# A change to a kernel

A Trainium2 kernel in raw Bass for eight cores. Each change is traced through the code before it is run; then its result is given, and at the end why.

## The inputs

From the reference program:

~~~python
kernel_name = 'mk_macaron_d1_jaxref_1024_852b52'
def setup_inputs(seed: int = 0):
    np.random.seed(seed)
    _w = jnp.asarray
    def _L0_attn_setup():
        import jax, jax.numpy as jnp
        import numpy as np
        N_HEAD = 16
        LATENT = 32
        def _rotate_half(x):
            xe = x[..., ::2]
            xo = x[..., 1::2]
            return jnp.stack((-xo, xe), axis=-1).reshape(x.shape)
        def _rope_tables(T, latent_dim, dtype):
            inv_freq = 1.0 / 10000.0 ** (jnp.arange(0, latent_dim, 2, dtype=jnp.float32) / latent_dim)
            t = jnp.arange(T, dtype=jnp.float32)
            freqs = jnp.outer(t, inv_freq)
            cos = jnp.repeat(jnp.cos(freqs), 2, axis=-1)[:, :latent_dim]
            sin = jnp.repeat(jnp.sin(freqs), 2, axis=-1)[:, :latent_dim]
            return (cos.astype(dtype), sin.astype(dtype))
        key = jax.random.key(seed)
        ks = jax.random.split(key, 14)
        C = 1024
        hd = C // N_HEAD
        L = LATENT
        s = 0.02
        return {'x': jax.random.normal(ks[0], (4, 2048, C), jnp.float32), 'c_attn_w': jax.random.normal(ks[1], (3 * C, C), jnp.float32) * s, 'c_attn_b': jnp.zeros((3 * C,), jnp.float32), 'q2l_w': jax.random.normal(ks[2], (L, hd), jnp.float32) * s, 'q2l_b': jnp.zeros((L,), jnp.float32), 'kv2l_w': jax.random.normal(ks[3], (L, hd), jnp.float32) * s, 'kv2l_b': jnp.zeros((L,), jnp.float32), 'l2o_w': jax.random.normal(ks[4], (hd, L), jnp.float32) * s, 'l2o_b': jnp.zeros((hd,), jnp.float32), 'wqk_w': jax.random.normal(ks[5], (L, L), jnp.float32) * s, 'wqk_b': jnp.zeros((L,), jnp.float32), 'cproj_w': jax.random.normal(ks[6], (C, C), jnp.float32) * s, 'cproj_b': jnp.zeros((C,), jnp.float32)}
    _L0_attn_in = _L0_attn_setup()
    def _L0_ffn_setup():
        import jax, jax.numpy as jnp
        import numpy as np
        R = 64
        key = jax.random.key(seed)
        k1, k2, k3 = jax.random.split(key, 3)
        B, S, D_IN, D_OUT = (8, 4096, 1024, 1024)
        x = jax.random.normal(k1, (B, S, D_IN), dtype=jnp.float32)
        weight = jax.random.normal(k2, (D_OUT, D_IN), dtype=jnp.float32) * (1.0 / np.sqrt(D_IN))
        disha = jax.random.normal(k3, (R, D_OUT), dtype=jnp.float32) * 0.01
        return {'x': x, 'weight': weight, 'disha': disha}
    _L0_ffn_in = _L0_ffn_setup()
    _d = {
        "L0_attn_x": _L0_attn_in["x"],
        "L0_attn_c_attn_w": _L0_attn_in["c_attn_w"],
        "L0_attn_c_attn_b": _L0_attn_in["c_attn_b"],
        "L0_attn_q2l_w": _L0_attn_in["q2l_w"],
        "L0_attn_q2l_b": _L0_attn_in["q2l_b"],
        "L0_attn_kv2l_w": _L0_attn_in["kv2l_w"],
        "L0_attn_kv2l_b": _L0_attn_in["kv2l_b"],
        "L0_attn_l2o_w": _L0_attn_in["l2o_w"],
        "L0_attn_l2o_b": _L0_attn_in["l2o_b"],
        "L0_attn_wqk_w": _L0_attn_in["wqk_w"],
        "L0_attn_wqk_b": _L0_attn_in["wqk_b"],
        "L0_attn_cproj_w": _L0_attn_in["cproj_w"],
        "L0_attn_cproj_b": _L0_attn_in["cproj_b"],
        "L0_ffn_weight": _L0_ffn_in["weight"],
        "L0_ffn_disha": _L0_ffn_in["disha"],
    }
    _x0 = _d["L0_attn_x"]
    _d["L0_attn_x"] = jax.random.normal(jax.random.fold_in(jax.random.key(seed), 1), (32, 2048, 1024), dtype=_x0.dtype)
    del _x0
    return _d
~~~

## The kernel

This version passes the check below. Parts that the changes do not touch are left out, as marked.

~~~python
import math
import numpy as np
import ml_dtypes
import contextlib
import concourse.bass as bass
import concourse.mybir as mybir
from concourse.bass_utils import run_bass_kernel_spmd
F32 = mybir.dt.float32
BF16 = mybir.dt.bfloat16
AF = mybir.ActivationFunctionType
ALU = mybir.AluOpType
AX = mybir.AxisListType
BF = ml_dtypes.bfloat16
N_CORES = 8
D = 1024
LAT = 32
T = 512
NXA = 6
NXC = 6
NX = NXA + NXC
NKV = 5
ISQL = 1.0 / math.sqrt(LAT)
EPS = 1e-5
class Counts:
# ... lines 25 to 30 left out
    def up(self, sem, key, by=1):
        self.total[sem] = self.total.get(sem, 0) + by
        self.marks[sem, key] = self.total[sem]
        return self.sems[sem], by
    def at(self, sem, key):
        return 1 if self.known is None else self.known.marks[sem, key]
    def wait_ge(self, eng, who, sem, key):
        v = self.at(sem, key)
        if self.known is not None and self.seen.get((who, sem), 0) < v:
            self.seen[who, sem] = v
            eng.wait_ge(self.sems[sem], v)
def _host_consts(seq):
# ... lines 43 to 56 left out
        headsum[32 * r:32 * r + 32, r] = 1.0
    pick = np.zeros((128, 128), np.float32)
    pick[0] = 1.0
    pick[32] = 1.0
    consts = np.concatenate([causal, ident, swap, np.ones((128, 128), np.float32), pick, headsum], axis=1)
# ... lines 62 to 68 stand in the diff
    _lay_down(bpc, seq, counted)
    final = Counts(counted)
    return _lay_down(bpc, seq, final)
def _ahead(n, ns):
    o = [("F1", 0, 0), ("F1", 0, 1), ("st2", 0), ("F1", 1, 0), ("F1", 1, 1),
         ("ap2", 0), ("st2", 1), ("F1", 2, 0), ("T2", 0), ("F1", 2, 1), ("ap2", 1),
         ("st2", 2), ("F1", 3, 0), ("T2", 1), ("F1", 3, 1), ("ap2", 2), ("st2", 3)]
# ... lines 76 to 85 stand in the diff
              ("QK", 5), ("R", 4), ("NQ",), ("QK", 6), ("R", 5), ("QK", 7), ("R", 6), ("V", 1), ("R", 7), ("V", 2),
              ("NK",), ("V", 3), ("MB",)]
    o = [(k[0], n) + k[1:] for k in o]
    if n == 0:
        o = [("st1", 0, j) for j in range(4)] + o + [("st1", 1, j) for j in range(4) if ns > 1]
    elif n + 1 < ns:
        for j, before in enumerate([("QK", n, 2), ("QK", n, 4), ("QK", n, 6), ("V", n, 1)]):
            o.insert(o.index(before), ("st1", n + 1, j))
    return o
def _behind(n):
    o = [("CP", 0, 0), ("CP", 0, 1), ("st3", 0), ("CP", 1, 0), ("CP", 1, 1), ("ap3", 0), ("st3", 1),
         ("CP", 2, 0), ("T3", 0), ("CP", 2, 1), ("ap3", 1), ("st3", 2), ("F2", 0, 0), ("T3", 1), ("F2", 0, 1),
# ... lines 98 to 107 stand in the diff
        n = PARTS.get(k[0], 1)
        out += [("part", k, p, n) for p in range(n - 1)] + [k]
    return out
def _tensor(k):
    u = k[1] if k[0] == "part" else k
    return TENSOR.get(u[0], 0) / PARTS.get(u[0], 1)
# ... lines 114 to 135 left out
    t = s % nt
    late = [] if t == 0 else [s - 2, s - 1] if t == nt - 1 else [s - 2]
    return [n for n in late if n >= 0]
def _plan(s, bpc, seq):
# ... lines 140 to 145 stand in the diff
    t = s % nt
    n = 4 * t + 4
    wide = [0.85 + 1.71 * (1 - max(0, c - 4 * t) / 4) for c in range(n)] * 4
    total, span = sum(map(_cost, fill)), sum(wide)
    pace = 0.98 if behind else 0.94
# ... lines 151 to 161 left out
    for c in range(4 * n):
# ... lines 163 to 175 left out
        if c == 0:
            o.insert(o.index(("S", s, 1)) + 1, ("mask", s, 0))
# ... lines 178 to 182 left out
def _lay_down(bpc, seq, K):
    NT = seq // T
    NS = bpc * NT
# ... lines 186 to 192 left out
    d_wattn = dram("w_attn", [3 * D, D])
    d_cpT = dram("cprojT", [D, D])
    d_cpb = dram("cproj_b", [1, D])
    d_ffnT = dram("ffnT", [D, D])
    d_disha2 = dram("disha2", [128, D])
    NSM = 256 + 192 + 256 + 48 + 8
    d_smalls = dram("smalls", [128, NSM])
# ... lines 200 to 204 left out
    def sb(name, shape, dt):
        return st.enter_context(nc.sbuf_tensor(name, shape, dt))
# ... lines 207 to 210 left out
    cp_w = sb("cp_w", [128, 4 * 1024], BF16)
    c_eff = sb("c_eff", [64, 1024], BF16)
    x_sb = sb("x_sb", [128, NX * 1024], F32)
# ... lines 214 to 216 left out
    lnT3 = sb("lnT3", [128, 2 * 1024], BF16)
    u_sb = sb("u_sb", [128, 2 * T], BF16)
    w_sb = sb("w_sb", [128, 2 * T], BF16)
    sq_sb = sb("sq_sb", [128, 4 * T], BF16)
    q_sb = sb("q_sb", [128, 2 * 4 * T], BF16)
    k_sb = sb("k_sb", [128, NKV * 4 * T], BF16)
    v_sb = sb("v_sb", [128, NKV * 4 * T], BF16)
    PT = sb("PT", [128, 2 * 4 * T], BF16)
    y_sb = sb("y_sb", [128, 3 * 4 * T], BF16)
    r_sb = sb("r_sb", [128, T], F32)
    yraw = sb("yraw", [128, T], F32)
# ... lines 228 to 230 left out
    smalls = sb("smalls_bf", [128, NSM], BF16)
# ... lines 232 to 234 left out
    bv4 = sb("bv4", [128, 4], BF16)
# ... lines 236 to 249 left out
    PS = st.enter_context(nc.psum_tensor("PS", [128, 4096], F32))
    PSB = PS.bitcast(BF16)
    causal, ident, swap = consts[:, 0:128], consts[:, 128:256], consts[:, 256:384]
    ones, pick, headsum = consts[:, 384:512], consts[:, 512:640], consts[:, 640:672]
    ROPE = ((smalls[:, 0:128], smalls[:, 128:256]), (ident, swap))
    bd_q, bd_kv, bd_l2o = smalls[:, 256:320], smalls[:, 320:384], smalls[:, 384:448]
    q2lT4, kv2lT4 = smalls[0:64, 448:576], smalls[0:64, 576:704]
    ba48, l2ob8 = smalls[0:64, 704:752], smalls[:, 752:760]
    me3 = me_w.ap().rearrange("p (d o) -> p d o", d=8)
    wqk3 = wqk_w.ap().rearrange("p (d o) -> p d o", d=8)
    wv3 = wv_w.ap().rearrange("p (d o) -> p d o", d=8)
    xT3 = xT_sb.ap().rearrange("p (d t) -> p d t", d=8)
    lnT2_3 = lnT2.ap().rearrange("p (d t) -> p d t", d=8)
    lnT3_4 = lnT3.ap().rearrange("p (b d t) -> p b d t", b=2, d=8)
    y4 = y_sb.ap().rearrange("p (b g t) -> p b g t", b=3, g=4)
# ... lines 265 to 271 stand in the diff
        s = i % NXA
        return x_sb[:, 1024 * s + lo:1024 * s + hi]
    def xc(i, lo=0, hi=1024):
        s = NXA + i % NXC
        return x_sb[:, 1024 * s + lo:1024 * s + hi]
    for s in SEMS:
        K.sems[s] = st.enter_context(nc.semaphore(s))
    plan = [k for s in range(-1, NS + 1) for k in _plan(s, bpc, seq)]
    CHUNKS = [(k[1], k[2]) for k in plan if k[0] == "PV"]
    chunk_no = {k: i for i, k in enumerate(CHUNKS)}
    APPLY = [k for k in plan if k[0] in ("ap2", "ap3")]
    apply_no = {k: i for i, k in enumerate(APPLY)}
# ... lines 284 to 286 left out
    def copier(what, n):
        s = step_of[what, n, 0]
        return ("act", "act_done") if s < 0 or s >= NS or s % NT < 2 else ("dve", "dve_done")
    def emptied(k):
# ... lines 291 to 308 stand in the diff
            b, t = divmod(n, NT)
            return b, slice(T * t + 128 * j, T * t + 128 * j + 128)
        def load_x(i):
            b, rows = part(i)
            sy.dma_start(out=xa(i), in_=d_x[b, rows, :]).then_inc(*K.up("xin%d" % (i % NXA), i, 16))
        def load_rope(n):
# ... lines 315 to 329 stand in the diff
        sy.dma_start(out=r_sb[:, 0:NSM - 512], in_=d_smalls[:, 512:NSM]).then_inc(*K.up("small_in", 0, 16))
        sy.dma_start(out=bias3[:], in_=d_bias3).then_inc(*K.up("small_in", 0, 16))
        for c in range(8):
            sy.dma_start(out=x_sb[:, 1024 * (3 + c):1024 * (4 + c)],
                         in_=d_ffnT[128 * c:128 * c + 128, :]).then_inc(*K.up("me_in%d" % c, 0, 16))
        for i in range(3):
            load_x(i)
# ... lines 337 to 351 stand in the diff
        def next_x(i):
            if i + NXA < NSUB:
                K.wait_ge(sy, "sync", "out%d" % (i % NXA), i)
                K.wait_ge(sy, "sync", "dve_done", ("ap2", i // 4, i % 4))
                load_x(i + NXA)
        def load_x1(i):
            s = NXA + i % NXC
# ... lines 359 to 365 stand in the diff
            b, rows = part(i)
            K.wait_ge(sy, "sync", "dve_done", ("ev", "F2", i // 4, i % 4, 1))
            sy.dma_start(out=d_out[b, rows, :], in_=xc(i)).then_inc(*K.up("out%d" % (NXA + i % NXC), i, 16))
        for k in plan:
            if k[0] == "F1" and k[3] == 1:
# ... lines 371 to 376 left out
            elif k[0] == "F2" and k[3] == 1:
# ... lines 378 to 381 left out
            elif k[0] == "QK" and k[2] == 7 and k[1] + 1 < NS:
                K.wait_ge(sy, "sync", "dve_done", ("ev", "QK", k[1], 7))
                load_rope(k[1] + 1)
        for j in range(min(NXC, NSUB)):
            K.marks["out%d" % (NXA + j), "last"] = K.total["out%d" % (NXA + j)]
            K.wait_ge(sy, "sync", "out%d" % (NXA + j), "last")
    def pool_prog(pool):
        pool.memset(mhalf[:], -0.5).then_inc(*K.up("pool_done", "const"))
        pool.memset(phalf[:], 0.5).then_inc(*K.up("pool_done", "const"))
        def load_xT(n):
            b, t = divmod(n, NT)
            if n > 0:
                K.wait_ge(pool, "pool", "pe_done", ("F1", n - 1, 3, 1))
# ... lines 395 to 398 left out
        def rstd(what, n, j):
# ... lines 400 to 402 left out
            pool.tensor_scalar(vv[:, i:i + 1], mv[:, 2 * i + 1:2 * i + 2], f, f * EPS, ALU.mult,
                               ALU.add).then_inc(*K.up("pool_done", ("vv", what, n, j)))
# ... lines 405 to 407 left out
        def square(n, m):
            K.wait_ge(pool, "pool", "act_done", ("ev", "R", n, m))
            if m >= 4:
                K.wait_ge(pool, "pool", "pe_done", ("NQ", n))
            elif n > 0:
                K.wait_ge(pool, "pool", "pe_done", ("NK", n - 1))
            src = qk_dst(n, m)
            pool.tensor_tensor(sq_sb[:, T * (m % 4):T * (m % 4) + T], src, src, ALU.mult).then_inc(
                *K.up("pool_done", ("sq", n, m)))
        def bound(n):
            K.wait_ge(pool, "pool", "dve_done", ("ev", "MB", n))
            pool.tensor_tensor(mroot[:], mx[:], phalf[:], ALU.pow).then_inc(*K.up("pool_done", ("mroot", n)))
            K.wait_ge(pool, "pool", "pool_done", ("mroot", n))
            if n >= 2:
# ... lines 422 to 431 stand in the diff
                bound(k[1])
            elif k[0] == "F1" and k[2:] == (3, 1) and k[1] + 1 < NS:
                load_xT(k[1] + 1)
    def qk_dst(n, m):
        if m < 4:
            return q_sb[:, 2048 * (n % 2) + T * m:2048 * (n % 2) + T * m + T]
        return k_sb[:, 2048 * (n % NKV) + T * (m - 4):2048 * (n % NKV) + T * (m - 4) + T]
    def pe_prog(pe):
        def share(k, p, n):
            return range(8 * p // n, 8 * (p + 1) // n), start_unit(k) if p == 0 else dense(k)
        def start_unit(k):
            u = unit_no[k]
            if u >= 2:
                K.wait_ge(pe, "pe", *emptied(UNITS[u - 2]))
            return dense(k)
        def f1(n, j, h, p=3, of=4):
            ds, bk = share(("F1", n, j, h), p, of)
            K.wait_ge(pe, "pe", "xt_in", n)
            for d in ds:
                if n == 0:
                    K.wait_ge(pe, "pe", "dve_done", ("me", d))
                mm = pe.matmul(bank(bk), xT3[:, d, 128 * j:128 * j + 128],
                               me_w[:, 1024 * d + 512 * h:1024 * d + 512 * h + 512],
                               start=(d == 0), stop=(d == 7))
            if p == of - 1:
                mm.then_inc(*K.up("pe_done", ("F1", n, j, h)))
        def turn(what, n, j):
            bk = start_unit((what, n, j))
# ... lines 460 to 462 left out
            for d in range(8):
                mm = pe.transpose(PSB4[:, bk, d, :], ln_sb[:, 1024 * p + 128 * d:1024 * p + 128 * d + 128], ident)
            mm.then_inc(*K.up("pe_done", (what, n, j)))
        def qk(n, m, p=3, of=4):
            ds, bk = share(("QK", n, m), p, of)
# ... lines 468 to 475 stand in the diff
            if p == of - 1:
                mm.then_inc(*K.up("pe_done", ("QK", n, m)))
        def rope(n, m):
            bk = start_unit(("R", n, m))
            K.wait_ge(pe, "pe", "dve_done", ("ev", "QK", n, m))
            for i, src in enumerate((u_sb, w_sb)):
                mm = pe.matmul(bank(bk), ROPE[m // 4][i], src[:, T * (m % 2):T * (m % 2) + T],
                               start=(i == 0), stop=(i == 1))
            mm.then_inc(*K.up("pe_done", ("R", n, m)))
        def norms(what, n):
            bk = start_unit((what, n))
            K.wait_ge(pe, "pe", "pool_done", ("sq", n, 3 if what == "NQ" else 7))
            for g in range(4):
                mm = pe.matmul(PS[32 * g:32 * g + 32, 512 * bk:512 * bk + 512], headsum,
                               sq_sb[:, T * g:T * g + T], start=True, stop=True, tile_position=(0, 32 * g))
            mm.then_inc(*K.up("pe_done", (what, n)))
        def spread(n):
            bk = start_unit(("MB", n))
            K.wait_ge(pe, "pe", "dve_done", ("diag", n))
            pe.matmul(bank(bk, 128), ones, diag[:], start=True, stop=True).then_inc(*K.up("pe_done", ("MB", n)))
        def value(n, j, p=3, of=4):
# ... lines 497 to 504 stand in the diff
            if p == of - 1:
                mm.then_inc(*K.up("pe_done", ("V", n, j)))
        def project(n, j, h, p=1, of=2):
            gs, bk = ((0, 1) if p == 0 else (2, 3)), start_unit(("CP", n, j, h)) if p == 0 else dense(("CP", n, j, h))
            K.wait_ge(pe, "pe", "dve_done", ("y", n, 3))
            if p == 0:
                pe.matmul(bank(bk), pick[0:64, :], c_eff[:, 512 * h:512 * h + 512], start=True, stop=False)
            for g in gs:
                mm = pe.matmul(bank(bk), y4[:, n % 3, g, 128 * j:128 * j + 128],
                               cp_w[:, 1024 * g + 512 * h:1024 * g + 512 * h + 512], start=False, stop=(g == 3))
            if p == of - 1:
                mm.then_inc(*K.up("pe_done", ("CP", n, j, h)))
        def f2(n, j, h, p=3, of=4):
            ds, bk = share(("F2", n, j, h), p, of)
            K.wait_ge(pe, "pe", *emptied(("T3", n, j)))
            for d in ds:
                mm = pe.matmul(bank(bk), lnT3_4[:, j % 2, d, :],
                               me_w[:, 1024 * d + 512 * h:1024 * d + 512 * h + 512],
                               start=(d == 0), stop=(d == 7))
            if p == of - 1:
                mm.then_inc(*K.up("pe_done", ("F2", n, j, h)))
        def scores(n, i):
            t = n % NT
            g, c = divmod(i, nchunk(n))
# ... lines 529 to 531 left out
            if i == 0:
                K.wait_ge(pe, "pe", "act_done", ("ev", "R", n, 7))
            if e > 0:
                K.wait_ge(pe, "pe", "act_done", ("exp",) + CHUNKS[e - 1])
            for r in range(4):
                mm = pe.matmul(PS[:, 512 * r + off:512 * r + 512],
                               k_sb[32 * r:32 * r + 32, 2048 * kt + T * g + 128 * (c % 4):
                                    2048 * kt + T * g + 128 * (c % 4) + 128],
                               q_sb[32 * r:32 * r + 32, 2048 * (n % 2) + T * g + off:2048 * (n % 2) + T * g + T],
                               start=True, stop=True, tile_position=(32 * r, 0))
            mm.then_inc(*K.up("pe_done", ("S", n, i)))
        def values(n, i):
            t = n % NT
            g, c = divmod(i, nchunk(n))
# ... lines 546 to 548 left out
            if c >= 4 * t:
                K.wait_ge(pe, "pe", "dve_done", ("mask", n, i))
                K.wait_ge(pe, "pe", "dve_done", ("ev", "V", n, c - 4 * t))
            else:
                K.wait_ge(pe, "pe", "act_done", ("exp", n, i))
            if c == 0 and e > 0:
# ... lines 555 to 562 stand in the diff
                          v_sb[:, 2048 * kt + 512 * (c % 4) + 128 * g + 32 * r:
                               2048 * kt + 512 * (c % 4) + 128 * g + 32 * r + 32],
                          PT4[:, e % 2, r, off:], start=first, stop=last, tile_position=(0, 32 * r))
            for r in range(4):
                mm = pe.matmul(PS[32 * r:32 * r + 32, 2560 + off:3072], ones[:, 0:32], PT4[:, e % 2, r, off:],
# ... lines 568 to 611 stand in the diff
            K.wait_ge(pe, "pe", "act_done", ("mecast", c))
            for h in range(2):
                mm = pe.matmul(bank(h), ones, me_w[:, 1024 * c + 512 * h:1024 * c + 512 * h + 512],
                               start=(c == 0), stop=(c == 7))
        mm.then_inc(*K.up("pe_done", "mesum"))
        K.wait_ge(pe, "pe", "dve_done", "smalls")
        pe.matmul(PS[:, 1024:1024 + 48], q2lT4, ba48, start=True, stop=True)
        pe.matmul(PS[:, 1536:1536 + 48], kv2lT4, ba48, start=True, stop=True).then_inc(
            *K.up("pe_done", "biases"))
        for k in plan:
# ... lines 622 to 627 left out
            elif k[0] == "F1":
                f1(*k[1:])
            elif k[0] in ("T2", "T3"):
                turn(*k)
            elif k[0] == "QK":
                qk(*k[1:])
            elif k[0] == "R":
                rope(*k[1:])
            elif k[0] in ("NQ", "NK"):
                norms(*k)
            elif k[0] == "MB":
                spread(k[1])
            elif k[0] == "V":
                value(*k[1:])
            elif k[0] == "CP":
                project(*k[1:])
            elif k[0] == "F2":
# ... lines 645 to 652 stand in the diff
        if what == "T2":
            if n > 0:
                K.wait_ge(eng, who, "pe_done", ("QK", n - 1, 7))
                K.wait_ge(eng, who, "pe_done", ("V", n - 1, 3))
            dst = lnT2_3[:, :, 128 * j:128 * j + 128]
        else:
            if j >= 2:
                K.wait_ge(eng, who, "pe_done", ("F2", n, j - 2, 1))
            elif n > 0:
                K.wait_ge(eng, who, "pe_done", ("F2", n - 1, j + 2, 1))
            dst = lnT3_4[:, j % 2, :, :]
        if who == "act":
# ... lines 665 to 680 stand in the diff
            col = 4 * (int(what[2]) - 1) + j
            p = stats.count % 2
            x = xc if what == "st3" else xa
            if what == "st1":
                K.wait_ge(dve, "dve", "xin%d" % (i % NXA), i)
                if i > 0:
                    K.wait_ge(dve, "dve", "dve_done", stats.last)
            else:
                K.wait_ge(dve, "dve", "dve_done", ("ev", "F1" if what == "st2" else "CP", n, j, 1))
# ... lines 690 to 695 left out
            stats.last = (what, n, j)
            stats.count += 1
        stats.count = 0
        def apply(what, n, j):
# ... lines 700 to 706 left out
            dve.tensor_scalar(ln_sb[:, 1024 * (a % 2):1024 * (a % 2) + 1024], (xc if what == "ap3" else xa)(i), mv[:, 2 * col:2 * col + 1],
                              rs[:, col:col + 1], ALU.subtract, ALU.mult).then_inc(*K.up("dve_done", (what, n, j)))
        def f1_add(n, j, h):
            i = 4 * n + j
            k = ("F1", n, j, h)
# ... lines 712 to 714 left out
            dve.scalar_tensor_tensor(x, bank(dense(k)), rs[:, j:j + 1], x, ALU.mult, ALU.add).then_inc(
                *K.up("dve_done", ("ev",) + k))
        def cp_add(n, j, h):
            k = ("CP", n, j, h)
            K.wait_ge(dve, "dve", "pe_done", k)
            i = 4 * n + j
            K.wait_ge(dve, "dve", "xin%d" % (NXA + i % NXC), i)
            x = xc(i, 512 * h, 512 * h + 512)
            dve.tensor_tensor(x, bank(dense(k)), x, ALU.add).then_inc(*K.up("dve_done", ("ev",) + k))
        def f2_add(n, j, h):
            k = ("F2", n, j, h)
# ... lines 726 to 728 left out
            dve.scalar_tensor_tensor(x, bank(dense(k)), 0.5, x, ALU.mult, ALU.add).then_inc(
                *K.up("dve_done", ("ev",) + k))
        def rotate(n, m):
            k = ("QK", n, m)
# ... lines 733 to 735 left out
            if m >= 2:
                K.wait_ge(dve, "dve", "pe_done", ("R", n, m - 2))
            elif n > 0:
                K.wait_ge(dve, "dve", "pe_done", ("R", n - 1, m + 6))
            for dst, tab in ((u_sb, cos_sb), (w_sb, sin_sb)):
                dve.scalar_tensor_tensor(dst[:, p:p + T], bank(dense(k)), bqk[:, m:m + 1], tab[:],
                                         ALU.add, ALU.mult).then_inc(*K.up("dve_done", ("ev",) + k))
        def norm_max(what, n):
# ... lines 744 to 747 left out
            dve.reduce_max((nq if what == "NQ" else nk)[:], bank(dense(k)), axis=AX.X).then_inc(
                *K.up("dve_done", ("ev",) + k))
            if what == "NK":
                K.wait_ge(dve, "dve", "dve_done", ("ev",) + k)
                if n % NT == 0:
                    dve.tensor_scalar(kmax[:], nk[:], 1e-15, None, ALU.max).then_inc(*K.up("dve_done", ("kmax", n)))
                else:
                    dve.tensor_tensor(kmax[:], kmax[:], nk[:], ALU.max).then_inc(*K.up("dve_done", ("kmax", n)))
# ... lines 756 to 758 left out
                if n > 0:
                    K.wait_ge(dve, "dve", "pe_done", ("MB", n - 1))
# ... lines 761 to 763 left out
        def head_max(n):
            k = ("MB", n)
# ... lines 766 to 768 left out
            src = bank(dense(k), 128).rearrange("p (g w) -> p g w", g=4)[:, :, 0:4]
            dve.reduce_max(mx[:], src, axis=AX.X).then_inc(*K.up("dve_done", ("ev",) + k))
        def value_copy(n, j):
            k = ("V", n, j)
# ... lines 773 to 775 left out
            dst = v_sb[:, 2048 * (n % NKV) + 512 * j:2048 * (n % NKV) + 512 * j + 512]
            dve.tensor_copy(dst, bank(dense(k))).then_inc(*K.up("dve_done", ("ev",) + k))
        def mask(n, i):
            c = i % nchunk(n) - 4 * (n % NT)
            if c >= 0:
                e = chunk_no[n, i]
                sq = PT4[:, e % 2, :, 128 * c:128 * c + 128]
                K.wait_ge(dve, "dve", "act_done", ("exp", n, i))
                dve.tensor_tensor(sq, sq, causal.unsqueeze(1).to_broadcast([128, 4, 128]), ALU.mult).then_inc(
# ... lines 785 to 792 stand in the diff
            K.wait_ge(dve, "dve", "dve_done", ("yraw", n, g))
            if n >= 3:
# ... lines 795 to 831 stand in the diff
            m = x_sb[:, 1024 * (3 + c):1024 * (4 + c)]
            dve.tensor_tensor(m, m, x_sb[:, 11 * 1024:12 * 1024], ALU.add).then_inc(*K.up("dve_done", ("mesum", c)))
        K.wait_ge(dve, "dve", "small_in", 0)
        dve.tensor_copy(smalls[:, 0:512], yraw[:]).then_inc(*K.up("dve_done", "smalls"))
        dve.tensor_copy(smalls[:, 512:NSM], r_sb[:, 0:NSM - 512]).then_inc(*K.up("dve_done", "smalls"))
        dve.tensor_scalar(wqkb[:], bias3[:, 2:3], ISQL, None, ALU.mult).then_inc(*K.up("dve_done", "wqkb"))
        dve.memset(c_eff[:], 0.0).then_inc(*K.up("dve_done", "czero"))
        K.wait_ge(dve, "dve", "pe_done", "biases")
        for r in range(4):
            row = slice(32 * r, 32 * r + 32)
            dve.tensor_scalar(bqk[row, 0:4], PS[row, 1024 + r:1024 + 16:4], bias3[row, 0:1], None,
                              ALU.add).then_inc(*K.up("dve_done", "biases"))
            dve.tensor_scalar(bqk[row, 4:8], PS[row, 1536 + 16 + r:1536 + 32:4], bias3[row, 1:2], None,
                              ALU.add).then_inc(*K.up("dve_done", "biases"))
            dve.tensor_scalar(bv4[row, :], PS[row, 1536 + 32 + r:1536 + 48:4], bias3[row, 1:2], None,
                              ALU.add).then_inc(*K.up("dve_done", "biases"))
        K.wait_ge(dve, "dve", "pe_done", "mesum")
        for c in range(8):
            m = x_sb[:, 1024 * (3 + c):1024 * (4 + c)]
            K.wait_ge(dve, "dve", "act_done", ("mecast", c))
            dve.scalar_tensor_tensor(me_w[:, 1024 * c:1024 * c + 1024], PS[:, 0:1024], -1.0 / D, m,
                                     ALU.mult, ALU.add).then_inc(*K.up("dve_done", ("me", c)))
        for k in plan:
# ... lines 855 to 858 left out
            elif k[0] == "F1":
                f1_add(*k[1:])
            elif k[0] in ("T2", "T3"):
                if copier(*k[0:2])[0] == "dve":
                    turn_copy(dve, "dve", *k)
            elif k[0] == "QK":
                rotate(*k[1:])
            elif k[0] in ("NQ", "NK"):
                norm_max(*k)
            elif k[0] == "MB":
                head_max(k[1])
            elif k[0] == "V":
                value_copy(*k[1:])
            elif k[0] == "CP":
                cp_add(*k[1:])
            elif k[0] == "F2":
                f2_add(*k[1:])
            elif k[0] == "mask":
                mask(*k[1:])
            elif k[0] == "end":
# ... lines 879 to 888 stand in the diff
            g, c = divmod(i, nchunk(n))
            off = max(0, 128 * (c - 4 * t))
            e = chunk_no[n, i]
            K.wait_ge(act, "act", "pe_done", ("S", n, i))
            if i == 0:
                K.wait_ge(act, "act", "pool_done", ("bexp", n))
            if e >= 2:
                K.wait_ge(act, "act", "pe_done", ("PV",) + CHUNKS[e - 2])
            b = 4 * (n % 2) + g
            act.activation(PT4[:, e % 2, :, off:], PS3[:, 0:4, off:], AF.Exp, bias=bexp[:, b:b + 1]).then_inc(
# ... lines 899 to 905 stand in the diff
        def keep(n, m):
            k = ("R", n, m)
            K.wait_ge(act, "act", "pe_done", k)
            if n >= 2:
                K.wait_ge(act, "act", "pe_done", ("S", n - 2, 4 * nchunk(n - 2) - 1))
            if m < 4:
                act.activation(qk_dst(n, m), bank(dense(k)), AF.Identity, bias=wqkb[:, 0:1], scale=ISQL).then_inc(
# ... lines 913 to 932 stand in the diff
                           AF.Copy).then_inc(*K.up("act_done", ("mecast", c)))
        for k in plan:
            if k[0] == "S":
                probs(*k[1:])
            elif k[0] == "R":
                keep(*k[1:])
            elif k[0] in ("T2", "T3"):
# ... lines 940 to 943 left out
            elif k[0] == "fold":
                fold(k[2])
# ... lines 946 to 953 left out
def _prep_shared(inputs, seq):
# ... lines 955 to 966 left out
    smalls = np.concatenate([
# ... lines 968 to 974 left out
    sh = {
# ... lines 976 to 980 left out
        "smalls": c(smalls), "bias3": c(bias3),
# ... lines 982 to 999 left out
~~~

## The check

Each version is built for the chip and then run in the instruction-level simulator with its race detector on. The run must end, and the outputs must be finite and agree with the reference within bounds. A version can fail by a data race, a semaphore race, a deadlock, NaN or inf, wrong values, a read of memory that it has not written, or a refusal by the build. The simulator fills memory that was never written with NaN and refuses most reads of bytes that still belong to an earlier tile.

## Change 1, to the kernel above

~~~diff
--- before.py
+++ after.py
@@ -62,7 +62,7 @@
     return dict(cos4=cos4.astype(BF), sin4=sin4.astype(BF), consts=consts.astype(BF))
 SEMS = (["pe_done", "dve_done", "act_done", "pool_done", "const_in", "small_in", "disha_in",
          "cpb_in", "rope_in", "xt_in"]
-        + ["me_in%d" % i for i in range(8)]
+        + ["me_in%d" % i for i in range(8)] + ["w_in%d" % i for i in range(12)] + ["cp_in"]
         + ["xin%d" % i for i in range(NX)] + ["out%d" % i for i in range(NX)])
 def build_program(bpc, seq):
     counted = Counts()
@@ -76,10 +76,11 @@
     if n == 0:
         o += [("T2", 2), ("ap2", 3), ("T2", 3)]
         for m in range(8):
-            o += [("fold", m), ("QK", m)] + ([("R", m - 1)] if m > 0 else [])
+            o += [("QK", m)] + ([("fold", 8 + (m - 1) // 2)] if m % 2 else []) + ([("R", m - 1)] if m > 0 else [])
             o += [("NQ",)] if m == 5 else []
-        o += [("fold", 8), ("R", 7), ("fold", 9), ("NK",), ("fold", 10), ("MB",), ("fold", 11)]
-        o += [("V", j) for j in range(4)] + [("fold", f) for f in range(12, 16)] + [("ceff",)]
+        o += [("V", 0), ("R", 7), ("V", 1), ("NK",), ("V", 2), ("MB",), ("V", 3)]
+        for m, k in enumerate([k for k in o if k[0] == "F1"]):
+            o.insert(o.index(k) + 1, ("fold", m))
     else:
         o += [("V", 0), ("T2", 2), ("ap2", 3), ("T2", 3)]
         o += [("QK", 0), ("QK", 1), ("R", 0), ("QK", 2), ("R", 1), ("QK", 3), ("R", 2), ("QK", 4), ("R", 3),
@@ -98,10 +99,12 @@
          ("CP", 3, 0), ("CP", 3, 1), ("ap3", 2), ("st3", 3), ("F2", 1, 0), ("T3", 2), ("F2", 1, 1), ("ap3", 3),
          ("F2", 2, 0), ("T3", 3), ("F2", 2, 1), ("F2", 3, 0), ("F2", 3, 1)]
     return [(k[0], n) + k[1:] for k in o]
-TENSOR = {"F1": 8, "QK": 8, "V": 8, "F2": 8, "CP": 5, "R": 3, "T2": 4, "T3": 4, "NQ": 1, "NK": 1}
+TENSOR = {"F1": 8, "QK": 8, "V": 8, "F2": 8, "CP": 5, "R": 3, "T2": 4, "T3": 4, "NQ": 1, "NK": 1, "CF": 3, "CE": 12}
 VECTOR = {"st1": 6, "st2": 6, "st3": 6, "ap2": 3, "ap3": 3, "F1": 3, "QK": 6, "V": 3, "CP": 3, "F2": 3,
-          "NQ": 3, "NK": 4, "MB": 2}
+          "NQ": 3, "NK": 4, "MB": 2, "CF": 3, "CE": 6}
 PARTS = {"F1": 4, "QK": 4, "V": 4, "F2": 4, "CP": 2}
+def _project():
+    return [("CF", 0, g, h) for g in range(4) for h in range(2)] + [("CE", 0, 0), ("CE", 0, 1)]
 def _split(o):
     out = []
     for k in o:
@@ -140,6 +143,8 @@
     nt = seq // T
     ns = bpc * nt
     behind = [k for n in (_behind_of(s, nt, ns) if s >= 0 else []) for k in _behind(n)]
+    if s == 0:
+        behind = _project()
     fill = _split(_weave(_ahead(s + 1, ns) if s + 1 < ns else [], behind))
     if not 0 <= s < ns:
         return fill
@@ -265,7 +270,23 @@
     PT4 = PT.ap().rearrange("p (b r t) -> p b r t", b=2, r=4)
     PS3 = PS.ap().rearrange("p (b w) -> p b w", b=8)
     PSB4 = PSB.ap().rearrange("p (b d w) -> p b d w", b=8, d=8)
-    wb = PT
+    cpb = lnT3.bitcast(F32)
+    def slab(k):
+        if k < 2:
+            return lnT3[:, 1024 * k:1024 * k + 1024]
+        if k < 6:
+            return PT[:, 1024 * (k - 2):1024 * (k - 2) + 1024]
+        if k < 12:
+            return y_sb[:, 1024 * (k - 6):1024 * (k - 6) + 1024]
+        if k < 14:
+            return q_sb[:, 2048 + 1024 * (k - 12):2048 + 1024 * (k - 12) + 1024]
+        if k < 16:
+            return sq_sb[:, 1024 * (k - 14):1024 * (k - 14) + 1024]
+        if k < 24:
+            kv, i = (k_sb, k - 16) if k < 20 else (v_sb, k - 20)
+            return kv[:, 2048 + 1024 * i:2048 + 1024 * i + 1024]
+        kv, i = (k_sb, k - 24) if k < 28 else (v_sb, k - 28)
+        return kv[:, 3 * 2048 + 1024 * i:3 * 2048 + 1024 * i + 1024]
     def bank(i, hi=512):
         return PS[:, 512 * i:512 * i + hi]
     def xa(i, lo=0, hi=1024):
@@ -291,18 +312,10 @@
         if k[0] in ("T2", "T3"):
             return copier(k[0], k[1])[1], ("ev",) + k
         return "act_done" if k[0] == "R" else "dve_done", ("ev",) + k
-    UNITS = [k for k in plan if k[0] in ("F1", "T2", "CP", "T3", "QK", "R", "NQ", "NK", "MB", "V", "F2")]
+    UNITS = [k for k in plan if k[0] in ("F1", "T2", "CP", "T3", "QK", "R", "NQ", "NK", "MB", "V", "F2", "CF", "CE")]
     unit_no = {k: i for i, k in enumerate(UNITS)}
     def dense(k):
         return 6 + unit_no[k] % 2
-    SLAB = [4 + k % 8 for k in range(24)] + [6 + k % 6 for k in range(8)]
-    def slab_use(k):
-        for b in range(k - 1, -1, -1):
-            if SLAB[b] == SLAB[k]:
-                return b
-        return None
-    def caster(k):
-        return ("dve", "dve_done") if k % 2 == 0 else ("act", "act_done")
     def sync_prog(sy):
         def part(i):
             n, j = divmod(i, 4)
@@ -315,15 +328,6 @@
             t = n % NT
             for dst, src in ((cos_sb, d_cos4), (sin_sb, d_sin4)):
                 sy.dma_start(out=dst[:], in_=src[:, T * t:T * t + T]).then_inc(*K.up("rope_in", n, 16))
-        def slab(k):
-            before = slab_use(k)
-            if before is not None:
-                K.wait_ge(sy, "sync", caster(before)[1], ("cast", before))
-            else:
-                K.wait_ge(sy, "sync", "dve_done", ("me", min(7, SLAB[k] - 3)))
-            src = d_wattn[128 * k:128 * k + 128, :] if k < 24 else d_cpT[128 * (k - 24):128 * (k - 24) + 128, :]
-            sy.dma_start(out=x_sb[:, 1024 * SLAB[k]:1024 * SLAB[k] + 1024], in_=src).then_inc(
-                *K.up("xin%d" % SLAB[k], ("slab", k), 16))
         sy.dma_start(out=x_sb[:, 11 * 1024:12 * 1024], in_=d_disha2).then_inc(*K.up("disha_in", 0, 16))
         sy.dma_start(out=consts[:], in_=d_consts).then_inc(*K.up("const_in", 0, 16))
         sy.dma_start(out=yraw[:], in_=d_smalls[:, 0:512]).then_inc(*K.up("small_in", 0, 16))
@@ -337,15 +341,11 @@
         load_rope(0)
         K.wait_ge(sy, "sync", "dve_done", ("me", 0))
         load_x(3)
-        for k in range(32):
-            slab(k)
-        K.wait_ge(sy, "sync", "dve_done", "smalls")
-        sy.dma_start(out=r_sb[0:1, :], in_=d_cpb[:, 0:512]).then_inc(*K.up("cpb_in", 0, 16))
-        sy.dma_start(out=yraw[0:1, :], in_=d_cpb[:, 512:1024]).then_inc(*K.up("cpb_in", 0, 16))
-        last = {SLAB[k]: k for k in range(32)}
         for i in range(4, min(NXA, NSUB)):
-            K.wait_ge(sy, "sync", caster(last[i])[1], ("cast", last[i]))
+            K.wait_ge(sy, "sync", "dve_done", ("me", i - 3))
             load_x(i)
+        K.wait_ge(sy, "sync", "pe_done", ("fold", 0))
+        sy.dma_start(out=cpb[0:1, 0:1024], in_=d_cpb).then_inc(*K.up("cpb_in", 0, 16))
         def keep_x1(i):
             K.wait_ge(sy, "sync", "dve_done", ("ev", "F1", i // 4, i % 4, 1))
             sy.dma_start(out=x1_d[i], in_=xa(i)).then_inc(*K.up("out%d" % (i % NXA), i, 16))
@@ -359,7 +359,7 @@
             if i >= NXC:
                 K.wait_ge(sy, "sync", "out%d" % s, i - NXC)
             else:
-                K.wait_ge(sy, "sync", caster(last[s])[1], ("cast", last[s]))
+                K.wait_ge(sy, "sync", "dve_done", ("me", min(7, s - 3)))
             K.wait_ge(sy, "sync", "out%d" % (i % NXA), i)
             sy.dma_start(out=xc(i), in_=x1_d[i]).then_inc(*K.up("xin%d" % s, i, 16))
         def store(i):
@@ -422,10 +422,20 @@
                 K.wait_ge(pool, "pool", "act_done", ("exp", n - 2, 4 * nchunk(n - 2) - 1))
             pool.tensor_scalar(bexp[:, 4 * (n % 2):4 * (n % 2) + 4], mroot[:], -1.0, None,
                                ALU.mult).then_inc(*K.up("pool_done", ("bexp", n)))
+        def load_slab(k):
+            src = d_wattn[128 * k:128 * k + 128, :] if k < 24 else d_cpT[128 * (k - 24):128 * (k - 24) + 128, :]
+            pool.dma_start(out=slab(k), in_=src).then_inc(
+                *K.up("w_in%d" % (k // 2) if k < 24 else "cp_in", ("slab", k // 2), 16))
         load_xT(0)
+        K.wait_ge(pool, "pool", "me_in4", 0)
+        for k in range(24):
+            load_slab(k)
         for k in plan:
             if k[0] in ("st1", "st2", "st3"):
                 rstd(*k)
+            elif k == ("fold", 0, 8):
+                for i in range(24, 32):
+                    load_slab(i)
             elif k[0] == "R":
                 square(*k[1:])
             elif k[0] == "MB":
@@ -468,8 +478,7 @@
             for j in range(4):
                 K.wait_ge(pe, "pe", *emptied(("T2", n, j)))
             if n == 0:
-                K.wait_ge(pe, "pe", "act_done", ("fold", 2 * m))
-                K.wait_ge(pe, "pe", "dve_done", ("fold", 2 * m + 1))
+                K.wait_ge(pe, "pe", "act_done", ("fold", m))
             for d in ds:
                 mm = pe.matmul(bank(bk), wqk_w[:, 1024 * d + 128 * m:1024 * d + 128 * m + 128],
                                lnT2_3[:, d, :], start=(d == 0), stop=(d == 7))
@@ -497,8 +506,7 @@
             ds, bk = share(("V", n, j), p, of)
             K.wait_ge(pe, "pe", *emptied(("T2", n, j)))
             if n == 0:
-                K.wait_ge(pe, "pe", "act_done", ("fold", 22))
-                K.wait_ge(pe, "pe", "dve_done", ("fold", 23))
+                K.wait_ge(pe, "pe", "act_done", ("fold", 11))
             for d in ds:
                 mm = pe.matmul(bank(bk), lnT2_3[:, d, 128 * j:128 * j + 128], wv_w[:, 512 * d:512 * d + 512],
                                start=(d == 0), stop=(d == 7))
@@ -555,8 +563,6 @@
                 b = CHUNKS[e - 1]
                 K.wait_ge(pe, "pe", "act_done", ("ln", b[0], b[1] // nchunk(b[0])))
                 K.wait_ge(pe, "pe", "dve_done", ("yraw", b[0], b[1] // nchunk(b[0])))
-            if e == 0:
-                K.wait_ge(pe, "pe", "dve_done", ("y", -1, 3))
             first, last = c == 0, c == nchunk(n) - 1
             for r in range(4):
                 pe.matmul(PS[32 * r:32 * r + 32, 2048 + off:2560],
@@ -568,44 +574,36 @@
                                start=first, stop=last, tile_position=(0, 32 * r))
             mm.then_inc(*K.up("pe_done", ("PV", n, i)))
         def fold(f):
+            bk = 2 + 2 * (f % 2)
+            K.wait_ge(pe, "pe", "w_in%d" % f, ("slab", f))
+            if f >= 2:
+                K.wait_ge(pe, "pe", "act_done", ("fold", f - 2))
+            else:
+                K.wait_ge(pe, "pe", "dve_done", "biases")
             for k in (2 * f, 2 * f + 1):
-                K.wait_ge(pe, "pe", caster(k)[1], ("cast", k))
-                if k < 24:
-                    bk = 2 + k % 2
-                    if k >= 2:
-                        K.wait_ge(pe, "pe", caster(k - 1)[1], ("fold", k - 2))
-                    else:
-                        K.wait_ge(pe, "pe", "dve_done", "biases")
-                    for c in range(8):
-                        mm = pe.matmul(PS[:, 512 * bk + 64 * c:512 * bk + 64 * c + 64],
-                                       wb[:, 1024 * (k % 4) + 128 * c:1024 * (k % 4) + 128 * c + 128],
-                                       bd_q if k < 8 else bd_kv, start=True, stop=True)
-                    mm.then_inc(*K.up("pe_done", ("fold", k)))
-                    continue
-                g, o = divmod(k - 24, 2)
-                for h in range(2):
-                    src = wb[:, 1024 * (k % 4) + 512 * h:1024 * (k % 4) + 512 * h + 512]
-                    bk = 2 * (g % 2) + h
-                    if o == 0 and g == 0:
-                        K.wait_ge(pe, "pe", "dve_done", ("me", 7))
-                    elif o == 0 and g == 1:
-                        K.wait_ge(pe, "pe", "dve_done", ("fold", 23))
-                        K.wait_ge(pe, "pe", "act_done", ("fold", 22))
-                    elif o == 0:
-                        K.wait_ge(pe, "pe", "dve_done", ("cpfold", g - 2, h))
-                    pe.matmul(PS[64 * o:64 * o + 64, 512 * bk:512 * bk + 512], bd_l2o, src,
-                              start=True, stop=True, tile_position=(0, 64 * o))
-                    mm = pe.matmul(PS[0:1, 512 * (4 + h):512 * (4 + h) + 512], l2ob8[:, k - 24:k - 23], src,
-                                   start=(k == 24), stop=False)
-                mm.then_inc(*K.up("pe_done", ("fold", k)))
-        def const_row():
+                for c in range(8):
+                    mm = pe.matmul(PS[:, 512 * (bk + k % 2) + 64 * c:512 * (bk + k % 2) + 64 * c + 64],
+                                   slab(k)[:, 128 * c:128 * c + 128], bd_q if k < 8 else bd_kv, start=True, stop=True)
+            mm.then_inc(*K.up("pe_done", ("fold", f)))
+        def fold_cp(n, g, h):
+            bk = start_unit(("CF", n, g, h))
+            for i in range(12, 16):
+                K.wait_ge(pe, "pe", "cp_in", ("slab", i))
+            for o in range(2):
+                mm = pe.matmul(PS[64 * o:64 * o + 64, 512 * bk:512 * bk + 512], bd_l2o,
+                               slab(24 + 2 * g + o)[:, 512 * h:512 * h + 512], start=True, stop=True,
+                               tile_position=(0, 64 * o))
+            mm.then_inc(*K.up("pe_done", ("CF", n, g, h)))
+        def const_row(n, h):
+            bk = start_unit(("CE", n, h))
+            row = PS[0:1, 512 * bk:512 * bk + 512]
+            for k in range(8):
+                pe.matmul(row, l2ob8[:, k:k + 1], slab(24 + k)[:, 512 * h:512 * h + 512], start=(k == 0), stop=False)
             for g in range(4):
-                for h in range(2):
-                    K.wait_ge(pe, "pe", "dve_done", ("cpfold", g, h))
-                    mm = pe.matmul(PS[0:1, 512 * (4 + h):512 * (4 + h) + 512], bv4[:, g:g + 1],
-                                   cp_w[:, 1024 * g + 512 * h:1024 * g + 512 * h + 512],
-                                   start=False, stop=(g == 3))
-            mm.then_inc(*K.up("pe_done", "ceff"))
+                K.wait_ge(pe, "pe", "dve_done", ("ev", "CF", n, g, h))
+                mm = pe.matmul(row, bv4[:, g:g + 1], cp_w[:, 1024 * g + 512 * h:1024 * g + 512 * h + 512],
+                               start=False, stop=(g == 3))
+            mm.then_inc(*K.up("pe_done", ("CE", n, h)))
         DENSE = {"F1": f1, "QK": qk, "V": value, "F2": f2, "CP": project}
         K.wait_ge(pe, "pe", "const_in", 0)
         for c in range(8):
@@ -645,8 +643,10 @@
                 f2(*k[1:])
             elif k[0] == "fold":
                 fold(k[2])
-            elif k[0] == "ceff":
-                const_row()
+            elif k[0] == "CF":
+                fold_cp(*k[1:])
+            elif k[0] == "CE":
+                const_row(*k[1:])
     def turn_copy(eng, who, what, n, j):
         bk = dense((what, n, j))
         K.wait_ge(eng, who, "pe_done", (what, n, j))
@@ -665,16 +665,13 @@
             eng.activation(dst, PSB4[:, bk, :, :], AF.Copy).then_inc(*K.up("act_done", ("ev", what, n, j)))
         else:
             eng.tensor_copy(dst, PSB4[:, bk, :, :]).then_inc(*K.up("dve_done", ("ev", what, n, j)))
-    def fold_dst(k):
-        if k < 16:
-            return wqk3[:, :, 64 * k:64 * k + 64]
-        return wv3[:, :, 64 * (k - 16):64 * (k - 16) + 64]
-    def fold_src(k):
-        return PS3[:, 2 + k % 2, :].rearrange("p (d w) -> p d w", d=8)
-    def cast_free(eng, who, k):
-        K.wait_ge(eng, who, "xin%d" % SLAB[k], ("slab", k))
-        if k >= 4:
-            K.wait_ge(eng, who, "pe_done", ("fold", k - 4))
+    def fold_dst(f):
+        if f < 8:
+            return wqk3[:, :, 128 * f:128 * f + 128].rearrange("p d (o w) -> p o d w", o=2)
+        return wv3[:, :, 128 * (f - 8):128 * (f - 8) + 128].rearrange("p d (o w) -> p o d w", o=2)
+    def fold_src(f):
+        bk = 2 + 2 * (f % 2)
+        return PS3[:, bk:bk + 2, :].rearrange("p o (d w) -> p o d w", d=8)
     def dve_prog(dve):
         def stats(what, n, j):
             i = 4 * n + j
@@ -785,8 +782,7 @@
                     *K.up("dve_done", ("mask", n, i)))
         def y_copy(n, g):
             K.wait_ge(dve, "dve", "pe_done", ("PV", n, (g + 1) * nchunk(n) - 1))
-            if n > 0 or g > 0:
-                K.wait_ge(dve, "dve", "dve_done", ("y", n, g - 1) if g else ("y", n - 1, 3))
+            K.wait_ge(dve, "dve", "dve_done", ("y", n, g - 1) if g else ("y", n - 1, 3) if n else "smalls")
             dve.tensor_copy(yraw[:], bank(4)).then_inc(*K.up("dve_done", ("yraw", n, g)))
         def y_scale(n, g):
             K.wait_ge(dve, "dve", "act_done", ("rinv", n, g))
@@ -795,37 +791,24 @@
                 K.wait_ge(dve, "dve", "pe_done", ("CP", n - 3, 3, 1))
             dve.tensor_tensor(y4[:, n % 3, g, :], yraw[:], r_sb[:], ALU.mult).then_inc(
                 *K.up("dve_done", ("y", n, g)))
-        def cast(k):
-            cast_free(dve, "dve", k)
-            dve.tensor_copy(wb[:, 1024 * (k % 4):1024 * (k % 4) + 1024],
-                            x_sb[:, 1024 * SLAB[k]:1024 * SLAB[k] + 1024]).then_inc(*K.up("dve_done", ("cast", k)))
-        def fold(f):
-            if f == 0:
-                cast(0)
-            if f < 15:
-                cast(2 * f + 2)
-            k = 2 * f + 1
-            K.wait_ge(dve, "dve", "pe_done", ("fold", k))
-            if f < 12:
-                dve.tensor_copy(fold_dst(k), fold_src(k)).then_inc(*K.up("dve_done", ("fold", k)))
-            else:
-                g = f - 12
-                for h in range(2):
-                    dve.tensor_copy(cp_w[:, 1024 * g + 512 * h:1024 * g + 512 * h + 512],
-                                    bank(2 * (g % 2) + h)).then_inc(*K.up("dve_done", ("cpfold", g, h)))
-        def const_row():
-            K.wait_ge(dve, "dve", "pe_done", "ceff")
+        def fold_cp(n, g, h):
+            k = ("CF", n, g, h)
+            K.wait_ge(dve, "dve", "pe_done", k)
+            dve.tensor_copy(cp_w[:, 1024 * g + 512 * h:1024 * g + 512 * h + 512], bank(dense(k))).then_inc(
+                *K.up("dve_done", ("ev",) + k))
+        def const_row(n, h):
+            k = ("CE", n, h)
+            K.wait_ge(dve, "dve", "pe_done", k)
             K.wait_ge(dve, "dve", "cpb_in", 0)
-            for h, row in ((0, r_sb), (1, yraw)):
-                dve.tensor_tensor(row[0:1, :], PS[0:1, 512 * (4 + h):512 * (4 + h) + 512], row[0:1, :],
-                                  ALU.add).then_inc(*K.up("dve_done", ("ceff", h)))
-            for h, row in ((0, r_sb), (1, yraw)):
-                K.wait_ge(dve, "dve", "dve_done", ("ceff", h))
-                hi = c_eff[0:1, 512 * h:512 * h + 512]
-                dve.tensor_copy(hi, row[0:1, :]).then_inc(*K.up("dve_done", ("chi", h)))
-                K.wait_ge(dve, "dve", "dve_done", ("chi", h))
-                dve.tensor_tensor(c_eff[32:33, 512 * h:512 * h + 512], row[0:1, :], hi, ALU.subtract).then_inc(
-                    *K.up("dve_done", ("y", -1, 3)))
+            row = cpb[0:1, 512 * h:512 * h + 512]
+            hi = c_eff[0:1, 512 * h:512 * h + 512]
+            dve.tensor_tensor(row, PS[0:1, 512 * dense(k):512 * dense(k) + 512], row, ALU.add).then_inc(
+                *K.up("dve_done", ("ev",) + k))
+            K.wait_ge(dve, "dve", "dve_done", ("ev",) + k)
+            dve.tensor_copy(hi, row).then_inc(*K.up("dve_done", ("chi", h)))
+            K.wait_ge(dve, "dve", "dve_done", ("chi", h))
+            dve.tensor_tensor(c_eff[32:33, 512 * h:512 * h + 512], row, hi, ALU.subtract).then_inc(
+                *K.up("dve_done", ("clo", h)))
         K.wait_ge(dve, "dve", "disha_in", 0)
         for c in range(8):
             K.wait_ge(dve, "dve", "me_in%d" % c, 0)
@@ -879,10 +862,10 @@
                 y_copy(*k[1:])
             elif k[0] == "ymul":
                 y_scale(*k[1:])
-            elif k[0] == "fold":
-                fold(k[2])
-            elif k[0] == "ceff":
-                const_row()
+            elif k[0] == "CF":
+                fold_cp(*k[1:])
+            elif k[0] == "CE":
+                const_row(*k[1:])
     def act_prog(act):
         def probs(n, i):
             t = n % NT
@@ -899,7 +882,7 @@
                 *K.up("act_done", ("exp", n, i)))
         def inverse(n, g):
             K.wait_ge(act, "act", "pe_done", ("PV", n, (g + 1) * nchunk(n) - 1))
-            K.wait_ge(act, "act", "dve_done", ("y", n, g - 1) if g else ("y", n - 1, 3))
+            K.wait_ge(act, "act", "dve_done", ("y", n, g - 1) if g else ("y", n - 1, 3) if n else "smalls")
             act.activation(r_sb[:], bank(5), AF.Ln).then_inc(*K.up("act_done", ("ln", n, g)))
             K.wait_ge(act, "act", "act_done", ("ln", n, g))
             act.activation(r_sb[:], r_sb[:], AF.Exp, scale=-1.0).then_inc(*K.up("act_done", ("rinv", n, g)))
@@ -913,20 +896,9 @@
                     *K.up("act_done", ("ev",) + k))
             else:
                 act.activation(qk_dst(n, m), bank(dense(k)), AF.Copy).then_inc(*K.up("act_done", ("ev",) + k))
-        def cast(k):
-            cast_free(act, "act", k)
-            act.activation(wb[:, 1024 * (k % 4):1024 * (k % 4) + 1024],
-                           x_sb[:, 1024 * SLAB[k]:1024 * SLAB[k] + 1024], AF.Copy).then_inc(
-                *K.up("act_done", ("cast", k)))
         def fold(f):
-            if f == 0:
-                cast(1)
-            if f < 15:
-                cast(2 * f + 3)
-            if f < 12:
-                k = 2 * f
-                K.wait_ge(act, "act", "pe_done", ("fold", k))
-                act.activation(fold_dst(k), fold_src(k), AF.Copy).then_inc(*K.up("act_done", ("fold", k)))
+            K.wait_ge(act, "act", "pe_done", ("fold", f))
+            act.activation(fold_dst(f), fold_src(f), AF.Copy).then_inc(*K.up("act_done", ("fold", f)))
         for c in range(8):
             K.wait_ge(act, "act", "dve_done", ("mesum", c))
             act.activation(me_w[:, 1024 * c:1024 * c + 1024], x_sb[:, 1024 * (3 + c):1024 * (4 + c)],
~~~

### Trace

1. The diff, hunk by hunk.
- `SEMS`: adds `w_in0` to `w_in11` and `cp_in`.
- `_ahead(0)`: fold units 0–7 follow the eight F1 units, 8–11 follow QK 1, 3, 5, 7. The old folds 12–15 and `ceff` go.
- `_project`, `TENSOR`, `VECTOR`, `_plan`: eight CF and two CE units become step 0's `behind`.
- `slab`, `cpb`: 32 weight slabs get homes in lnT3, PT, y_sb, q_sb, sq_sb, k_sb and v_sb. `cpb` is an fp32 view of lnT3.
- `UNITS`: CF and CE use banks 6/7. SLAB and caster go.
- sync: slab loads go, x 4 and 5 wait on `me`, and `cpb` loads after fold 0.
- pool: casting slab DMAs, with increments on `w_in` and `cp_in`.
- PE, ACT, DVE: fold is one unit on banks 2/3 or 4/5, emptied by ACT. CF and CE replace the cprojT fold and the constant row.
- First `y_copy` and `inverse` wait on `smalls`. The PV wait on `("y", -1, 3)` goes.

2. Do the slab addresses fit? Slabs 0–1 end at lnT3 column 2048, slabs 2–5 at PT 4096, and slabs 6–11 at y_sb 6144. Slabs 12–13 take q_sb 2048–4096 and slabs 14–15 take sq_sb 0–2048. Slabs 16–23 take slots 1 and 2 of k_sb and v_sb. Slabs 24–31 take 6144–10240 of each, which is slots 3 and 4, ending exactly at 5*2048. All are inside their tensors and none overlap.

3. Can a normal writer reach a slab before its fold has read it? The earliest is sq_sb: `square(0, 0)` waits on `("ev", "R", 0, 0)`, which waits on PE's R. PE issues fold 7 after F1(0,3,1), before any R, and matmuls complete in order. PT is written by exp after `scores`, which wait on R 7. The q, k and v slots 1 and 2 are written by step 0's `_ahead(1)`, whose PE units follow fold 11. Slots 3 and 4 are first written for n = 3, in step 2, after CF and CE in step 0. Those overwrites are ordered through `pe_done`.

4. Is the fold order right on its banks? Fold 0 has bk 2 and fold 1 has bk 4, both waiting on `biases`, which is DVE's read of banks 2 and 3. Fold 2 returns to bk 2 after `act_done ("fold", 0)`, and fold 11 uses bk 4 after fold 9. `fold_src` gives [128, 2, 8, 64] and `fold_dst(f)` the same shape. Slab 2f+o lands at column 128f+64o, the old 64k. QK m needs columns 128m to 128m+127, which is fold m. V waits on fold 11, which writes the last 128 columns.

5. Scores write banks 0–3 and PV banks 4–5. `scores` with i == 0 waits on ACT's `("ev", "R", 0, 7)`. ACT's fold 11 precedes R 7 in the plan, so all fold reads are counted in. With the constant row moved to banks 6/7, the removed PV wait at e == 0 guarded nothing else there.

6. yraw and r_sb first hold the small weights. `y_copy(0,0)` and `inverse(0,0)` now wait on `"smalls"`, whose mark is the second of the two copies. Both reads are over before either buffer is rewritten.

7. Slots of x_sb: x 4 and 5 wait on `("me", 1)` and `("me", 2)`, and those slots held chunks c = 1 and 2. Slots 6–11 wait on `("me", min(7, s - 3))`. Slot 11 held disha2, read by every `mesum`, all of which precede `me` 7. Removing slab traffic leaves `xin` with only x loads.

8. Could sync block on `pe_done ("fold", 0)`? Fold 0 needs `w_in0`, issued by pool after `load_xT(0)` and `me_in4`, plus `biases`. None needs a later sync instruction. No cycle is seen.

9. `cpb` reuses partition 0 of lnT3 after fold 0, and that fold read slabs 0 and 1. DVE waits on `cpb_in` before using it. T3 copies overwrite lnT3 only after PE's T3, which needs `ap3`, issued by DVE after the constant row; the cumulative `dve_done` covers the last read. The `bitcast` to a wider type gives 1024 fp32 columns.

10. CF puts two matmuls on partitions 0–63 and 64–127 of one dense bank. CE is one contiguous accumulation: start at k == 0, stop at g == 3, with a `dve_done` wait for each cp_w piece. Its operands (l2ob8, bv4, slabs) are written before that. `emptied` returns `dve_done ("ev",) + k`, which both DVE functions increment. By the printed line of `_behind_of`, CP(0) first arises in step 2 where nt is 4, well after `("clo", 1)`. The weave's own lines are left out.

11. Are DMA increments kept distinct? For `w_in`, slabs 2f and 2f+1 increment `w_in%f` by 16 each. The mark is 32, the total, and PE waits only for 32. No subset of those increments meets it.

12. `cp_in` differs. Pool at `("fold", 0, 8)` runs
`for i in range(24, 32): load_slab(i)`
with no wait between the eight DMAs. Every one goes to `"cp_in"`, adding 16. Marks become ("slab", 12) = 32, 13 = 64, 14 = 96 and 15 = 128.

13. `fold_cp` runs
`for i in range(12, 16): K.wait_ge(pe, "pe", "cp_in", ("slab", i))`.
On the first CF, `seen` is 0, so four real waits are emitted: 32, 64, 96, 128. What can satisfy 32? The Trainium skill's DMA page says that a DMA's engines finish independently and that in-flight DMAs sharing a semaphore fill each other's count. Early increments from slabs 26–31 can therefore meet the wait meant for 24 and 25. The same holds at 64 and 96.

14. Does anything order those increments before the waits? PE waits on no other completion of these transfers, and pool never waits between them. Being on one queue gives no order: the skill denies FIFO completion. Data is safe, because 128 is the full total and precedes the first matmul, so no stale slab is read. The defect is only in the semaphore: three waits that different increments can meet. A printed use of a shared DMA semaphore, `small_in`, marks one key at the full total, and the `me_in` and `w_in` families are split one per group.

15. Weighing: memory order, banks, indices, legality and progress close as far as the printed lines go. What remains is `cp_in` at 32, 64 and 96, emitted on every build. The check's race detector should report those partial waits as a semaphore race at the first CF. The doubt is whether a detector accepts them because the following wait for 128 covers all the data. The forecast is a semaphore race.

Verdict before the run: it fails with a semaphore race (chance of passing: 36 in 100).

### Result

The version failed with a semaphore race.

~~~text
SemaphoreRace: PE (I-5025) waits for semaphore $130 cp_in >= 32, which can be met by Pool (I-21973) (incremented it to 16), Pool (I-21974) (incremented it to 32) and also by Pool (I-21979) (incremented it to 112), Pool (I-21980) (incremented it to 128): on hardware the wait may pass after either.
~~~

## Trying a fix

Steps 12 to 14 found this fault: PE's wait for cp_in >= 32 can be met by Pool I-21973 and I-21974, or by I-21979 and I-21980. One wait for mark ("slab", 15), 128, replaces all four; w_in waits already use totals.

~~~diff
--- before.py
+++ after.py
@@ -588,6 +588,5 @@
         def fold_cp(n, g, h):
             bk = start_unit(("CF", n, g, h))
-            for i in range(12, 16):
-                K.wait_ge(pe, "pe", "cp_in", ("slab", i))
+            K.wait_ge(pe, "pe", "cp_in", ("slab", 15))
             for o in range(2):
                 mm = pe.matmul(PS[64 * o:64 * o + 64, 512 * bk:512 * bk + 512], bd_l2o,
~~~

Eight DMAs add 16 each, so 128 needs every increment, and no subset can meet the only wait left. The data guarantee is the same, because 128 already preceded the first CF matmul, and no instruction or semaphore is added. The risk is a second fault behind this one, in the slab overlays, the left-out weave or the cpb row. The printed orders for these close, so a pass is likely. Chance of passing: 85 in 100.

The patched version passed the check.

The run confirms that the check accepts one wait for 128; the patched version was not run on a chip. The patch only quiets the check: the first CF matmul starts on the same count as before. It gives up no overlap and no part of the change. "The printed orders for these close" is too broad: the weave's own lines are left out. Another place to mend is the semaphore itself: one per pair of slabs, as `w_in` has, would make each wait a full total of 32; this was not run.

## Why change 1 failed

The Trainium skill's DMA page decides it: DMAs in flight together on one semaphore can fill each other's count. Before the change each cprojT slab used the `xin` semaphore of its slot, and sync waited for the slot's last cast before loading it again. A chip would not be harmed (not run): the failing version also waits for the full count, by which all the data has landed.

The trace in hindsight. Steps 12 and 13 decided it.

Step 3 is false where it says "The q, k and v slots 1 and 2 are written by step 0's `_ahead(1)`". With `n % NKV`, slot 2 of k_sb and v_sb is written for n = 2, in step 1's `_ahead(2)`; n = 1 writes slot 1. q_sb has only slots 0 and 1, by `n % 2`. Its sentence "Slots 3 and 4 are first written for n = 3" is wrong in the same way for slot 4, which is first written for n = 4, in step 3. The ordering after fold 11, and after CF and CE, still holds.

Step 10 left the weave open, since its lines are left out. The failing run settles step 15's doubt: a later wait for 128 does not excuse the partial ones. The patched version passed, so the check found no second fault behind them.

To carry over. When a change puts several unordered DMAs on one semaphore, compute every threshold that is waited for: any below the sum of all increments in flight can be met by the wrong DMAs, even if a wait for the full sum follows at once.
